# A change to a kernel

A Trainium2 kernel in Tile. Each change is traced through the code before it is run; then its result is given, and at the end why.

## The inputs

From the reference program:

~~~python
kernel_name = 'mk_decoder_postln_d2_seqx_r4_93d3ae'
~~~

The reference program's inputs, by name, type and shape:

~~~text
x: float32 [4, 512, 256]
ctx_1024: float32 [4, 512, 256]
mask_BxSxS2_bk1: bool [4, 512, 512]
L0_attn_fwd_in_proj_w: float32 [1024, 256]
L0_attn_fwd_conv_w: float32 [512, 4]
L0_attn_fwd_conv_b: float32 [512]
L0_attn_fwd_x_proj_w: float32 [48, 512]
L0_attn_fwd_dt_proj_w: float32 [512, 16]
L0_attn_fwd_dt_proj_b: float32 [512]
L0_attn_fwd_A_log: float32 [512, 16]
L0_attn_fwd_D: float32 [512]
L0_attn_fwd_out_proj_w: float32 [256, 512]
L0_attn_bwd_in_proj_w: float32 [1024, 256]
L0_attn_bwd_conv_w: float32 [512, 4]
L0_attn_bwd_conv_b: float32 [512]
L0_attn_bwd_x_proj_w: float32 [48, 512]
L0_attn_bwd_dt_proj_w: float32 [512, 16]
L0_attn_bwd_dt_proj_b: float32 [512]
L0_attn_bwd_A_log: float32 [512, 16]
L0_attn_bwd_D: float32 [512]
L0_attn_bwd_out_proj_w: float32 [256, 512]
L0_attn_ln_gamma: float32 [256]
L0_attn_ln_beta: float32 [256]
L0_xattn_w_q: float32 [16, 256, 64]
L0_xattn_w_k: float32 [16, 256, 64]
L0_xattn_w_v: float32 [16, 256, 64]
L0_xattn_w_o: float32 [1024, 256]
L0_xattn_b_o: float32 [256]
L0_xattn_gamma: float32 [256]
L0_xattn_beta: float32 [256]
L0_ffn_shared_up: float32 [1, 256, 1024]
L0_ffn_shared_down: float32 [1, 1024, 256]
L0_ffn_routed_up: float32 [8, 256, 1024]
L0_ffn_routed_down: float32 [8, 1024, 256]
L0_ffn_router_w: float32 [256, 8]
L1_attn_Wq: float32 [256, 256]
L1_attn_bq: float32 [256]
L1_attn_Wk: float32 [256, 256]
L1_attn_bk: float32 [256]
L1_attn_Wv: float32 [256, 256]
L1_attn_bv: float32 [256]
L1_attn_Wo: float32 [256, 256]
L1_attn_bo: float32 [256]
L1_attn_Wq_lsr: float32 [16, 16, 32]
L1_attn_Wk_lsr: float32 [16, 16, 32]
L1_xattn_W_Q: float32 [16, 256, 16]
L1_xattn_W_K: float32 [16, 256, 16]
L1_xattn_W_V: float32 [16, 256, 16]
L1_xattn_g_w: float32 [256, 256]
L1_xattn_g_b: float32 [256]
L1_xattn_out_w: float32 [256, 256]
L1_xattn_out_b: float32 [256]
L1_ffn_t_emb: float32 [4, 256]
L1_ffn_sw1: float32 [256, 512]
L1_ffn_sb1: float32 [512]
L1_ffn_sw3: float32 [256, 512]
L1_ffn_sb3: float32 [512]
L1_ffn_sw2: float32 [512, 256]
L1_ffn_sb2: float32 [256]
L1_ffn_w1: float32 [8, 256, 256]
L1_ffn_b1: float32 [8, 256]
L1_ffn_w2: float32 [8, 256, 256]
L1_ffn_b2: float32 [8, 256]
~~~

## The kernel

This version passes the check below. Parts that the changes do not touch are left out, as marked.

~~~python
from contextlib import ExitStack
import numpy as np
import concourse.bass as bass
import concourse.tile as tile
from concourse import mybir
from concourse._compat import with_exitstack
F32 = mybir.dt.float32
R32 = mybir.dt.float32r
U8 = mybir.dt.uint8
BF = mybir.dt.bfloat16
U32 = mybir.dt.uint32
I32 = mybir.dt.int32
# ... lines 13 to 16 left out
B, S, D = 4, 512, 256
NT = B * S
P = 128
TB = S // P
# ... lines 21 to 23 left out
NE = 8
# ... lines 25 to 52 left out
def layernorm4(nc, k, y, out, name):
    mv = k.small.tile([P, TB, 2], F32, name="ln_mv")
    for i in range(TB):
        st = k.small.tile([P, 6], F32, name="ln_st")
        nc.vector.bn_stats(st, y[:, i, :])
        nc.vector.bn_aggr(mv[:, i, :], st)
    r = rstd_of(nc, k.small, mv[:, :, 1], TB, k.nhalf, EPS, "ln", k)
    for i in range(TB):
        nc.vector.tensor_scalar(out[:, i, :], y[:, i, :], mv[:, i, 0:1], r[:, i : i + 1], ALU.subtract, ALU.mult)
def to_T(nc, k, x, name, pool, psum, tag, bufs=None, psum_bufs={}, tag_=None):
    xT = pool.tile([P, D // P, S], F32, name=name, tag=tag_ or name, bufs=bufs)
    for c in range(D // P):
        ps = psum.tile([P, S], F32, name=name + "_ps", tag=tag, **psum_bufs)
        for i in range(TB):
            nc.tensor.transpose(ps[:, i * P : (i + 1) * P], x[:, i, c * P : (c + 1) * P], k.ident)
        if c % 2:
            nc.scalar.copy(xT[:, c, :], ps)
# ... lines 70 to 89 left out
def mamba_pre(nc, tc, k, a, b, di, m, big, med, ps, dram):
# ... lines 91 to 94 left out
    src = a["xT"] if di == 0 else a["xTr"]
    nc.sync.dma_start(out=m.xT, in_=src[:, b, :].rearrange("(c p) t -> p c t", p=P))
# ... lines 97 to 119 left out
    nc.scalar.copy(dlb, pd)
# ... lines 121 to 127 left out
    nc.scalar.copy(m.C, pt)
# ... lines 129 to 146 left out
def mamba_scan(nc, tc, k, a, di, m, big, med, ps):
# ... lines 148 to 156 left out
    for n in range(NST + 1):
# ... lines 158 to 161 left out
        for c in range(4):
# ... lines 163 to 174 left out
            if len(late) > 1 or n == NST and c == 3:
                add(*late.pop(0))
# ... lines 177 to 223 left out
def softmax_rows(nc, k, sp, n, bias, scale, smp, small, name, z, bufs=3):
    sm = smp.tile([P, 512], F32, name=name + "_sm", bufs=bufs)
    mx = small.tile([P, 1], F32, name=name + "_mx")
    nc.vector.tensor_tensor_reduce(sm[:, 0:n], sp, bias, -scale, 3.0e38, ALU.add, ALU.min, accum_out=mx)
    nc.scalar.activation(sm[:, 0:n], sm[:, 0:n], AF.Exp, bias=mx, scale=-1.0, accum_out=z)
    return sm
# ... lines 230 to 233 left out
def xattn_keys(nc, k, a, kv, wp, med, ps):
    wk, wv = load_w(nc, wp, a["x_wk"], "x_wk"), load_w(nc, wp, a["x_wv"], "x_wv")
    for b in range(B):
        ctxT = med.tile([P, 2, S], F32, name="x_ctxT")
        nc.sync.dma_start(out=ctxT, in_=a["ctxT"][:, b, :].rearrange("(c p) t -> p c t", p=P))
        for c in range(8):
            pk = ps.tile([P, S], F32, name="x_pk", tag="kv")
# ... lines 241 to 243 left out
            nc.scalar.copy(hi, pk)
# ... lines 245 to 247 left out
            for n, t in enumerate((hi, lo)):
                nc.sync.dma_start(out=kv.k[n, b, c], in_=t.bitcast(F32))
        for i in range(TB):
            v = med.tile([P, 2, S], F32, name="x_vw")
            for c in range(2):
                pv = ps.tile([P, S], F32, name="x_pv", tag="kv")
                for kk in range(2):
                    nc.tensor.matmul(pv, lhsT=ctxT[:, kk, i * P : (i + 1) * P], rhs=wv[:, kk, c * S : (c + 1) * S], start=kk == 0, stop=kk == 1)
                nc.scalar.copy(v[:, c, :], pv)
                yield
            nc.sync.dma_start(out=kv.v[b, i], in_=v.rearrange("p c n -> p (c n)"))
def xattn(nc, tc, k, a, b, kv, xin, big, med, ps, xout):
# ... lines 260 to 264 left out
    cnt = k.small.tile([P, TB], F32, name="x_cnt")
# ... lines 266 to 275 left out
    def values(hg):
        v = big.tile([P, TB, D], F32, name="x_v", bufs=2)
        nc.sync.dma_start(out=v, in_=kv.v[b, :, :, hg * D : (hg + 1) * D].rearrange("i p n -> p i n"))
        return v
    def queries(pair, dst):
# ... lines 281 to 285 left out
        nc.scalar.copy(hi, pq)
# ... lines 287 to 298 left out
    def keys(pair):
        st = []
        for e in range(2):
            t = med.tile([P, S], R32, name="x_sk", bufs=4)
            for half in range(2):
                nc.sync.dma_start(out=t.bitcast(F32)[64 * half : 64 * half + 64, :], in_=kv.k[0, b, pair, 64 * e : 64 * e + 64, :])
            st.append(t)
        lo = med.tile([P, S], R32, name="x_kl", bufs=2)
        nc.sync.dma_start(out=lo.bitcast(F32), in_=kv.k[1, b, pair])
# ... lines 308 to 314 left out
    def settle(pair, z, pa, oT):
        h2 = pair % 2
        nc.vector.reciprocal(z, z)
        nc.vector.tensor_tensor(z, z, bc(cnt, 2, 2), ALU.add)
        kv.mark = z[0:1, 0, 0:1]
        zr = med.tile([P, TB, 2, 64], F32, name="x_zr")
        nc.scalar.copy(zr, z.unsqueeze(3).to_broadcast([P, TB, 2, 64]))
        pz = ps.tile([P, S], F32, name="x_pz", tag="xtp", bufs=2)
        for i in range(TB):
            nc.tensor.transpose(pz[:, i * P : (i + 1) * P], zr[:, i, :, :].rearrange("p h d -> p (h d)"), k.ident)
        zT = med.tile([P, S], F32, name="x_zT", tag="x_zr")
        nc.scalar.copy(zT, pz)
        yield
        nc.vector.tensor_tensor(oT[:, h2, :], pa, zT, ALU.mult)
        if h2:
            wo = wt["x_wo"]
            yield
            yield
            for j in range(2):
                po = ps.tile([P, 2, D], F32, name="x_po", tag="xtp", bufs=2)
                for i in range(2):
                    t0 = (2 * j + i) * P
                    for hh in range(2):
                        nc.tensor.matmul(po[:, i, :], lhsT=oT[:, hh, t0 : t0 + P], rhs=wo[:, hh, :], start=hh == 0, stop=hh == 1)
                nc.vector.tensor_tensor(cb[:, 2 * j : 2 * j + 2, :], po, cb[:, 2 * j : 2 * j + 2, :], ALU.add)
                yield
# ... lines 341 to 343 left out
    for pair in range(8):
# ... lines 345 to 352 left out
        pa = ps.tile([P, S], F32, name="x_pa", tag="xpa", bufs=1)
        z = k.small.tile([P, TB, 2], F32, name="x_z")
        ex, pts = {}, {}
        def score(i, e):
            sp = ps.tile([P, S], F32, name="x_sp", tag="xps", bufs=2)
            r = slice(64 * e, 64 * e + 64)
            qs = cur["q"][e][:, i * P : (i + 1) * P]
            nc.tensor.matmul(sp, lhsT=qs, rhs=cur["k"][e], start=True, stop=False)
            nc.tensor.matmul(sp, lhsT=qs[r, :], rhs=cur["kl"][r, :], start=False, stop=True)
            ex[i, e] = softmax_rows(nc, k, sp, S, mb[:, i, :], 0.125, med, k.small, "x", z[:, i, e : e + 1])
        def turn(i, e):
            tp = ps.tile([P, TB, P], F32, name="x_tp", tag="xtp", bufs=2)
            for j in range(TB):
                nc.tensor.transpose(tp[:, j, :], ex[i, e][:, j * P : (j + 1) * P], k.ident)
            pts[i, e] = med.tile([P, TB, P], F32, name="x_pT", bufs=4)
            nc.scalar.copy(pts[i, e], tp)
        def mix(i):
            for j in range(TB):
                for e in range(2):
                    c0 = h2 * P + e * 64
                    nc.tensor.matmul(pa[e * 64 : e * 64 + 64, i * P : (i + 1) * P], lhsT=v[:, j, c0 : c0 + 64], rhs=pts[i, e][:, j, :], start=j == 0, stop=j == TB - 1, tile_position=(0, e * 64), skip_group_check=True)
        for i in range(TB + 2):
            for e in range(2):
                if i < TB:
                    score(i, e)
                if 1 <= i <= TB:
                    turn(i - 1, e)
# ... lines 380 to 388 left out
            if i >= 2:
                mix(i - 2)
        pend = settle(pair, z, pa, oT)
# ... lines 392 to 395 left out
    mv = k.small.tile([P, TB, 2], F32, name="ln_mv")
    for i in range(TB):
        st = k.small.tile([P, 6], F32, name="ln_st")
        nc.vector.bn_stats(st, cb[:, i, :])
        nc.vector.bn_aggr(mv[:, i, :], st)
    sd = k.small.tile([P, TB], F32, name="x_sd")
    nc.gpsimd.tensor_scalar(sd, mv[:, :, 1], float(D) / (D - 1), None, ALU.mult)
    s2 = k.small.tile([P, TB], F32, name="x_s2")
# ... lines 404 to 406 left out
    z = cb if xout is None else xout
# ... lines 408 to 413 left out
    kv.out = z
def route(nc, k, lg, keep, pool, ps):
# ... lines 416 to 448 left out
    end = pool.tile([P, NE], F32, name="rt_end")
    nc.vector.tensor_tensor_scan(end, k.ones[:, 0:NE], nt, 0.0, ALU.mult, ALU.add)
    st = pool.tile([P, NE], F32, name="rt_st")
    nc.vector.tensor_tensor(st, end, nt, ALU.subtract)
# ... lines 453 to 464 left out
    nc.vector.tensor_tensor(te, bc(end, NTILE, 1), bc(k.iota8[:, 0:NTILE], NE, 2), ALU.is_le)
# ... lines 466 to 471 left out
def ffn_start(nc, k, a, m, wp, shp, xs, x2d):
# ... lines 473 to 476 left out
    m.sup = shp.tile([P, 2, 1024], F32, name="f_sup", tag="w0")
    m.sdn = shp.tile([P, 8, D], F32, name="f_sdn", tag="w1")
def ffn_up(nc, a, m, e, mark):
    t, n = ((m.sup, a["f_sup"]), (m.sdn, a["f_sdn"]))[e] if e < 2 else (m.wu[:, e - 2, :, :], a["f_rup"][e - 2])
    nc.gpsimd.tensor_copy(t[0:1, 0, 0:1], mark)
    nc.sync.dma_start(out=t, in_=n.rearrange("(c p) n -> p c n", p=P))
def ffn(nc, tc, k, a, accd, xs, xrt, yrt, m, wp, keep, med, ps):
# ... lines 484 to 493 left out
    for b in range(B):
        xT = to_T(nc, k, xs[b], "f_xT", med, ps, "fpt", bufs=4, tag_="f_hr")
        pg = ps.tile([P, TB, NE], F32, name="f_pg", tag="fpd")
        for i in range(TB):
            for kk in range(2):
                nc.tensor.matmul(pg[:, i, :], lhsT=xT[:, kk, i * P : (i + 1) * P], rhs=wr[:, kk, :], start=kk == 0, stop=kk == 1)
        nc.vector.tensor_copy(lg[:, b * TB : (b + 1) * TB, :], pg)
# ... lines 501 to 519 left out
    sc = []
    for j in range(NTB):
        for s in range(2):
            g = nc.gpsimd.indirect_dma_start(out=xrt, out_offset=bass.IndirectOffsetOnAxis(ap=m.slot[:, s, j : j + 1], axis=0), in_=xs[j // TB][:, j % TB, :], in_offset=None)
            for o in sc:
                tc.declare_no_dep(g.ins, o, reason="slots are distinct")
            sc.append(g.ins)
# ... lines 527 to 553 left out
    def turn(h):
        hT = med.tile([P, 8, P], F32, name="f_hT", bufs=2)
        for f in range(2):
            ph = ps.tile([P, TB, P], F32, name="f_ph", tag="fht", bufs=2)
            for c in range(4):
                nc.tensor.transpose(ph[:, c, :], h[:, f, c * P : (c + 1) * P], k.ident)
            if f:
                nc.scalar.copy(hT[:, 4 * f : 4 * f + 4, :], ph)
            else:
                nc.vector.tensor_copy(hT[:, 4 * f : 4 * f + 4, :], ph)
        return hT
# ... lines 565 to 574 left out
    for j in range(NTILE):
        hT = turn(h)
# ... lines 577 to 584 left out
def ffn_gather(nc, k, m, accd, yrt, xs, pool):
    for b in range(B):
# ... lines 587 to 615 left out
def attn_weights(nc, k, pool, a):
    w = pool.tile([P, 4, 2, D], F32, name="a_w", tag="w0")
    for i, n in enumerate("qkvo"):
        nc.sync.dma_start(out=w[:, i, :, :], in_=a["a_w" + n].rearrange("(c p) n -> p c n", p=P))
        setattr(k, "a_w" + n, w[:, i, :, :])
    r = pool.tile([P, 1540], F32, name="a_r", tag="w1")
    k.lsr = [r[:, 512 * i : 512 * i + 512].rearrange("p (c n) -> p c n", c=4) for i in range(2)]
    k.a_bv, k.a_bo = r[:, 1024:1280], r[:, 1280:1536]
    k.a_bq, k.a_bk = r[:, 1536:1538], r[:, 1538:1540]
    nc.gpsimd.memset(r[:, 0:1024], 0.0)
    for t, n in zip(k.lsr, ("a_lq", "a_lk")):
        for h in range(NH):
            c, i = h // 8 * 2 + h % 2, h % 8 // 2
            nc.sync.dma_start(out=t[(h % 8) * 16 : (h % 8) * 16 + 16, c, i * 32 : i * 32 + 32], in_=a[n][h])
    for t, n in ((k.a_bv, "a_bv"), (k.a_bo, "a_bo")):
        nc.scalar.dma_start(out=t, in_=a[n].partition_broadcast(P))
    for t, n in ((k.a_bq, "a_bq"), (k.a_bk, "a_bk")):
        nc.sync.dma_start(out=t, in_=a[n].rearrange("(c p) -> p c", p=P))
# ... lines 634 to 647 left out
    k.w2 = pool.tile([P, 8, 2, D], F32, name="g_w2")
    nc.sync.dma_start(out=k.w2, in_=a["g_w2"].rearrange("e (c p) n -> p e c n", p=P))
    nc.vector.tensor_scalar(k.w2, k.w2, 0.25, None, ALU.mult)
    k.gb1 = pool.tile([P, 8, 2], F32, name="g_gb1")
    nc.sync.dma_start(out=k.gb1, in_=a["g_b1"].rearrange("e (c p) -> p e c", p=P))
    k.bias2 = pool.tile([P, 8, D], F32, name="g_bias2")
def glu_bias(nc, k, pool, a):
    b2 = pool.tile([P, 8, D], F32, name="g_b2", bufs=1)
    nc.scalar.dma_start(out=b2, in_=a["g_b2"].partition_broadcast(P))
    for r in range(8):
        ea, eb = (3 * r) % 8, (3 * r + 7) % 8
        nc.gpsimd.tensor_tensor(k.bias2[:, r, :], b2[:, ea, :], b2[:, eb, :], ALU.add)
    nc.vector.tensor_scalar(k.g_b2s, k.g_b2s, 2.0, None, ALU.mult)
    nc.gpsimd.tensor_tensor(k.bias2, k.bias2, bc(k.g_b2s, 8, 1), ALU.add)
    nc.vector.tensor_scalar(k.bias2, k.bias2, 0.25, None, ALU.mult)
def fill_vpad(nc, vp, i, src, bias):
    sv = src.rearrange("p (g e d) -> p g e d", g=8, e=2)
    for e in range(2):
        dst = vp[:, i, :, e, e * 16 : e * 16 + 16]
        if bias is None:
            nc.scalar.copy(dst, sv[:, :, e, :])
        else:
            bv = bias.rearrange("p (g e d) -> p g e d", g=8, e=2)
            nc.vector.tensor_tensor(dst, sv[:, :, e, :], bv[:, :, e, :], ALU.add)
def l1_project(nc, tc, k, x, m, med, ps, dram):
    m.xT = to_T(nc, k, x, "a_xT", med, ps, m.tag, bufs=1)
    yield
    m.d = []
    qTs = []
    for wt, bt, nm in ((k.a_wq, k.a_bq, "q"), (k.a_wk, k.a_bk, "k")):
        qT = med.tile([P, 2, S], F32, name="a_T" + nm, bufs=1)
        qTs.append(qT)
        for c in range(2):
            pq = ps.tile([P, S], F32, name="a_pq", tag=m.tag)
            for kk in range(2):
                nc.tensor.matmul(pq, lhsT=wt[:, kk, c * P : (c + 1) * P], rhs=m.xT[:, kk, :], start=kk == 0, stop=kk == 1)
            nc.scalar.activation(qT[:, c, :], pq, AF.Identity, bias=bt[:, c : c + 1])
            yield
        m.d.append(dram.tile([2, NH, 32, S], F32, name="a_d" + nm))
    for c in range(4):
        for side in range(2):
            pq = ps.tile([P, S], F32, name="a_pq", tag=m.tag)
            nc.tensor.matmul(pq, lhsT=k.lsr[side][:, c, :], rhs=qTs[side][:, c // 2, :], start=True, stop=True)
            hi = med.tile([P, S], R32, name="a_hi", bufs=2)
            nc.scalar.copy(hi, pq)
            lo = med.tile([P, S], R32, name="a_lo", bufs=2)
            nc.vector.tensor_tensor(lo, pq, hi.bitcast(F32), ALU.subtract)
            for n, t in enumerate((hi, lo)):
                nc.sync.dma_start(out=m.d[side][n, 4 * c : 4 * c + 4, :, :].rearrange("r p t -> (r p) t"), in_=t.bitcast(F32))
            yield
def l1_stacks(nc, m, c4, big):
    st = []
    for side, parts in enumerate(((0, 1, 0), (0, 0, 1))):
        t = big.tile([96, 4, S], R32, name="a_s" + "qk"[side], bufs=3)
        for n, part in enumerate(parts):
            nc.sync.dma_start(out=t.bitcast(F32)[32 * n : 32 * n + 32, :, :], in_=m.d[side][part, 4 * c4 : 4 * c4 + 4, :, :].rearrange("r p t -> p r t"))
        st.append(t)
    return st
def l1_values(nc, k, m, ps):
    for j in range(2):
        pv = ps.tile([P, 2, D], F32, name="a_pv", tag=m.tag)
        for i in range(2):
            t0 = (2 * j + i) * P
            for kk in range(2):
                nc.tensor.matmul(pv[:, i, :], lhsT=m.xT[:, kk, t0 : t0 + P], rhs=k.a_wv[:, kk, :], start=kk == 0, stop=kk == 1)
            fill_vpad(nc, m.v, 2 * j + i, pv[:, i, :], k.a_bv)
        yield
def l1_out(nc, k, m, x, ps):
    nc.gpsimd.tensor_tensor(x, x, bc(k.a_bo, TB, 1), ALU.add)
    yield
    for j in range(2):
        two = slice(2 * j, 2 * j + 2)
        po = ps.tile([P, 2, D], F32, name="a_po", tag="pre")
        for i in range(2):
            t0 = (2 * j + i) * P
            for c in range(2):
                nc.tensor.matmul(po[:, i, :], lhsT=m.oT[:, c, t0 : t0 + P], rhs=k.a_wo[:, c, :], start=c == 0, stop=c == 1)
        nc.vector.tensor_tensor(x[:, two, :], po, x[:, two, :], ALU.add)
        yield
    layernorm4(nc, k, x, x, "a_ln")
# ... lines 728 to 752 stand in the diff
        else:
            nc.scalar.copy(pts[r][:, o : o + i + 1, :], tp[:, 0 : i + 1, :])
    def mix(m, c4, i):
        e = c4 % 2
        for j in range(i + 1):
            for r in range(4):
                nc.tensor.matmul(m.pa[32 * r : 32 * r + 32, i * P : (i + 1) * P], lhsT=m.v[:, j, c4 // 2 * 4 + r, e, :], rhs=pts[r][:, i * (i + 1) // 2 + j, :], start=e == 0 and i == 0, stop=e == 1 and i == TB - 1 and j == i, tile_position=(0, 32 * r), skip_group_check=True)
    def settle(m, c8):
        zs = k.small.tile([P, TB, 8], F32, name="a_zs", bufs=2)
        nc.vector.reciprocal(zs, m.z[:, :, c8 * 8 : c8 * 8 + 8])
        zr = med.tile([P, TB, 8, 16], F32, name="a_zr", bufs=1)
        nc.gpsimd.tensor_copy(zr, zs.unsqueeze(3).to_broadcast([P, TB, 8, 16]))
        pz = ps.tile([P, S], F32, name="a_pz", tag="pre")
        for i in range(TB):
            nc.tensor.transpose(pz[:, i * P : (i + 1) * P], zr[:, i, :, :].rearrange("p h d -> p (h d)"), k.ident)
# ... lines 768 to 785 stand in the diff
    nc.vector.tensor_tensor(dst[:, two, :], pp, ct[:, two, :], ALU.mult)
    rt = med.tile([P, 2, D], F32, name="r_rt", bufs=2)
    sw = lambda t: t.rearrange("p i (a t) -> p (i a) t", t=2)
    nc.vector.tensor_tensor(sw(rt), sw(pp)[:, :, ::-1], sw(st[:, two, :]), ALU.mult)
    nc.gpsimd.tensor_tensor(dst[:, two, :], dst[:, two, :], rt, ALU.add)
def ret_proj(nc, ps, src, wt, ip):
    pp = ps.tile([P, 2, D], F32, name="r_pp", tag="rp")
    for i in range(2):
        t0 = (2 * ip + i) * P
        for kk in range(2):
            nc.tensor.matmul(pp[:, i, :], lhsT=src[:, kk, t0 : t0 + P], rhs=wt[:, kk, :], start=kk == 0, stop=kk == 1)
    return pp
def ret_ctx(nc, tc, k, a, b, m, big, med, ps):
    ctxT = med.tile([P, 2, S], F32, name="r_ctxT", bufs=1)
    nc.sync.dma_start(out=ctxT, in_=a["ctxT"][:, b, :].rearrange("(c p) t -> p c t", p=P))
    m.vp = k.r_vpad[b % 2]
    v = big.tile([P, TB, D], F32, name="r_v", bufs=1)
    kx = big.tile([P, TB, D], F32, name="r_kx", bufs=1)
    for ip in range(2):
        pv = ret_proj(nc, ps, ctxT, k.r_wv, ip)
        nc.scalar.copy(v[:, 2 * ip : 2 * ip + 2, :], pv)
        for i in range(2):
            fill_vpad(nc, m.vp, 2 * ip + i, pv[:, i, :], None)
        yield
        rotate(nc, k, med, ret_proj(nc, ps, ctxT, k.r_wk, ip), k.cosk, k.sink, ip, kx)
        yield
    m.kE = big.tile([P, 2, 2, S], F32, name="r_kE", bufs=2)
    m.sb = big.tile([P, 2, TB - 1, P], F32, name="r_sb", bufs=2)
    for c in range(2):
        pt = ps.tile([P, S], F32, name="r_pt", tag="rp")
        for i in range(TB):
            nc.tensor.transpose(pt[:, i * P : (i + 1) * P], kx[:, i, c * P : (c + 1) * P], k.ident)
        nc.scalar.activation(m.kE[:, c, 0, :], pt, AF.Copy, scale=k.eo[:, 0:1])
        nc.scalar.activation(m.kE[:, c, 1, :], pt, AF.Copy, scale=k.eo[:, 1:2])
        yield
        pst = ps.tile([P, TB - 1, P], F32, name="r_pst", tag="rp")
        for i in range(TB - 1):
            nc.tensor.matmul(pst[:, i, :], lhsT=kx[:, i, c * P : (c + 1) * P], rhs=v[:, i, c * P : (c + 1) * P], start=True, stop=True)
        nc.vector.tensor_tensor(m.sb[:, c, :, :], pst, bc(k.bdm, TB - 1, 1), ALU.mult)
        for i in range(1, TB - 1):
            nc.gpsimd.tensor_tensor(m.sb[:, c, i, :], m.sb[:, c, i, :], m.sb[:, c, i - 1, :], ALU.add)
        yield
def ret_query(nc, tc, k, x, m, big, med, ps):
    xT = to_T(nc, k, x, "r_xT", med, ps, "rp", bufs=1)
    yield
    qx = big.tile([P, TB, D], F32, name="r_qx", bufs=1)
    m.gate = big.tile([P, TB, D], F32, name="r_gate", bufs=2)
    for ip in range(2):
        rotate(nc, k, med, ret_proj(nc, ps, xT, k.r_wq, ip), k.cosq, k.sinq, ip, qx)
        yield
        pg = ret_proj(nc, ps, xT, k.r_gw, ip)
        gl = med.tile([P, 2, D], F32, name="r_gl", bufs=1)
        nc.vector.tensor_tensor(gl, pg, bc(k.r_gb, 2, 1), ALU.add)
        th = med.tile([P, 2, D], F32, name="r_th", bufs=1)
        nc.scalar.activation(th, gl, AF.Tanh, scale=0.5)
        nc.vector.scalar_tensor_tensor(m.gate[:, 2 * ip : 2 * ip + 2, :], th, 1.0, gl, ALU.add, ALU.mult)
        yield
    m.qT = big.tile([P, 2, S], F32, name="r_qT", bufs=2)
    for c in range(2):
        pt = ps.tile([P, S], F32, name="r_pt", tag="rp")
        for i in range(TB):
            nc.tensor.transpose(pt[:, i * P : (i + 1) * P], qx[:, i, c * P : (c + 1) * P], k.ident)
        nc.scalar.copy(m.qT[:, c, :], pt)
        yield
def ret_norm(nc, k, x, m, ret, ip, med, ps):
    pn = ps.tile([P, 2, D], F32, name="r_pn", tag="rp")
    for i in range(2):
        for c in range(2):
            nc.tensor.transpose(pn[:, i, c * P : (c + 1) * P], ret[:, c, i * P : (i + 1) * P], k.ident)
    g = lambda t: t.rearrange("p i (h d) -> p (i h) d", d=16)
    mu = k.small.tile([P, 2 * NH], F32, name="r_mu", bufs=2)
    nc.vector.tensor_reduce(mu, g(pn), AX.X, ALU.add)
    nc.vector.tensor_scalar(mu, mu, 1.0 / 16, None, ALU.mult)
    xm = med.tile([P, 2, D], F32, name="r_xm", bufs=2)
    nc.vector.tensor_tensor(g(xm), g(pn), bc(mu, 16, 2), ALU.subtract)
    sq = med.tile([P, 2, D], F32, name="r_sq", bufs=1)
    nc.scalar.activation(sq, xm, AF.Square)
    yield
    va = k.small.tile([P, 2 * NH], F32, name="r_va", bufs=2)
    nc.vector.tensor_reduce(va, g(sq), AX.X, ALU.add)
    nc.gpsimd.tensor_scalar(va, va, 4.0 / 16, 4.0 * EPS, ALU.mult, ALU.add)
    rs = k.small.tile([P, 2 * NH], F32, name="r_rs", bufs=2)
# ... lines 868 to 877 left out
    nc.scalar.copy(yT, pt)
# ... lines 879 to 885 left out
def ret_mix(nc, tc, k, x, m, big, med, ps):
    nc.gpsimd.tensor_tensor(x, x, bc(k.r_ob, TB, 1), ALU.add)
    cells = [(ip, c, g) for ip in range(2) for c in range(2) for g in range(4)]
    norms = []
    sm, pr, ret = {}, {}, {}
    for t in range(len(cells) + 1):
        if t < len(cells):
            ip, c, g = cells[t]
            q = slice(32 * g, 32 * g + 32)
            ss = ps.tile([P, 2, 2, P], F32, name="r_ss", tag="ss")
            for i in range(2):
                t0 = (2 * ip + i) * P
                for e in range(2):
                    nc.tensor.matmul(ss[:, i, e, :], lhsT=m.kE[q, c, e, t0 : t0 + P], rhs=m.qT[q, c, t0 : t0 + P], start=True, stop=True, tile_position=(32 * g, 0))
# ... lines 900 to 902 left out
        if t > 0:
            ip, c, g = cells[t - 1]
            if g == 0:
                pr = ps.tile([P, 2 * P], F32, name="r_pr", tag="pr")
                for n, i in enumerate(i for i in (2 * ip, 2 * ip + 1) if i > 0):
                    o = (i % 2) * P
                    nc.tensor.matmul(pr[:, o : o + P], lhsT=m.sb[:, c, i - 1, :], rhs=m.qT[:, c, i * P : (i + 1) * P], start=n == 0, stop=False, skip_group_check=True)
            for e in range(2):
                for i in range(2):
                    nc.tensor.matmul(pr[32 * g : 32 * g + 32, i * P : (i + 1) * P], lhsT=m.vp[:, 2 * ip + i, c * 4 + g, e, :], rhs=sm[t - 1][:, i, e, :], start=False, stop=e == 1 and i == 1, tile_position=(0, 32 * g), skip_group_check=True)
            if g == 3:
                if c == 0:
                    ret = med.tile([P, 2, 2 * P], F32, name="r_ret", bufs=2)
                nc.scalar.copy(ret[:, c, :], pr)
# ... lines 917 to 925 left out
def l1_ffn(nc, tc, k, b2, xTb, big, med, ps, out):
    N2 = 2 * S
    hs = big.tile([P, 4, N2], F32, name="g_hs", bufs=1)
    for bb in range(2):
        sl = slice(bb * S, bb * S + S)
        for c in range(4):
            p1 = ps.tile([P, S], F32, name="g_p1", tag="aps")
            p3 = ps.tile([P, S], F32, name="g_p3", tag="aps")
            for pp, wt in ((p1, k.g_s1), (p3, k.g_s3)):
                for kk in range(2):
                    nc.tensor.matmul(pp, lhsT=wt[:, kk, c * P : (c + 1) * P], rhs=xTb[:, kk, sl], start=kk == 0, stop=kk == 1)
            ah = med.tile([P, S], F32, name="g_ah")
            nc.scalar.activation(ah, p1, AF.Identity, scale=0.5, bias=k.g_b1h[:, c : c + 1])
            th = med.tile([P, S], F32, name="g_th")
            nc.scalar.activation(th, ah, AF.Tanh)
            nc.vector.scalar_tensor_tensor(ah, th, 1.0, ah, ALU.add, ALU.mult)
            nc.vector.scalar_tensor_tensor(hs[:, c, sl], p3, k.g_b3s[:, c : c + 1], ah, ALU.add, ALU.mult)
    outv = out.rearrange("(g i r) d -> g r i d", g=2, r=8)
    for r in range(8):
        xr = [xTb[:, kk, r::8] for kk in range(2)]
        hr = []
        for e in ((3 * r) % 8, (3 * r + 7) % 8):
            pe = ps.tile([P, 2, P], F32, name="g_pe", tag="aps")
            hh = med.tile([P, 2, P], F32, name="g_hh", bufs=4)
            for f in range(2):
                for kk in range(2):
                    nc.tensor.matmul(pe[:, f, :], lhsT=k.w1[:, e, kk, f * P : (f + 1) * P], rhs=xr[kk], start=kk == 0, stop=kk == 1)
                nc.scalar.activation(hh[:, f, :], pe[:, f, :], AF.Gelu, bias=k.gb1[:, e, f : f + 1])
            hr.append((e, hh))
        py = ps.tile([P, D], F32, name="g_py", tag="aps")
        for c in range(4):
            nc.tensor.matmul(py, lhsT=hs[:, c, r::8], rhs=k.g_s2[:, c, :], start=c == 0, stop=False)
        for kk in range(2):
            nc.tensor.matmul(py[:, kk * P : (kk + 1) * P], lhsT=xr[kk], rhs=k.ident, start=False, stop=False)
        for n, (e, hh) in enumerate(hr):
            for f in range(2):
                nc.tensor.matmul(py, lhsT=hh[:, f, :], rhs=k.w2[:, e, f, :], start=False, stop=n == 1 and f == 1)
        y = med.tile([P, D], F32, name="g_y")
        nc.vector.tensor_tensor(y, py, k.bias2[:, r, :], ALU.add)
        st = k.small.tile([P, 6], F32, name="g_st")
        nc.vector.bn_stats(st, y)
        mv = k.small.tile([P, 2], F32, name="g_mv")
        nc.vector.bn_aggr(mv, st)
        rs = rstd_of(nc, k.small, mv[:, 1:2], 1, k.nhalf, EPS, "g", k)
        nc.vector.tensor_scalar(y, y, mv[:, 0:1], rs, ALU.subtract, ALU.mult)
        nc.sync.dma_start(out=outv[b2, r], in_=y)
@with_exitstack
def body(ctx, tc, a, stage=6, src=None, frm=0):
    nc = tc.nc
    k = K()
    const = ctx.enter_context(tc.tile_pool(name="const", bufs=1))
    for n in ("ident", "rev"):
        t = const.tile([P, P], F32, name="c_" + n)
        nc.sync.dma_start(out=t, in_=a["c_" + n])
        setattr(k, n, t)
    k.nhalf = const.tile([P, 2 * NH], F32, name="nhalf")
    nc.gpsimd.memset(k.nhalf, -0.5)
    k.phalf = const.tile([P, NH], F32, name="phalf")
    nc.gpsimd.memset(k.phalf, 0.5)
    k.ln_g = load_row(nc, const, a["ln_g"], D, "ln_g")
    k.ln_b = load_row(nc, const, a["ln_b"], D, "ln_b")
    dram1 = ctx.enter_context(tc.tile_pool(name="dram1", bufs=1, space=bass.MemoryType.DRAM))
    x2d = dram1.tile([NT, D], F32, name="x2d")
    rows = lambda t, b: t[b * S : (b + 1) * S, :].rearrange("(i p) d -> p i d", p=P)
    outf = a["out"].rearrange("b s d -> (b s) d")
    def drive(g, n):
        for _ in range(n):
            if next(g, False) is False:
                return
    def opener(stack, prefix):
        def pool(name, bufs=1, **kw):
            if kw.get("space") != bass.MemoryType.DRAM:
                kw["reuse_waits"] = "tile"
            return stack.enter_context(tc.tile_pool(name=prefix + name, bufs=bufs, **kw))
        return pool
    end = lambda: iter(())
    def finish(xs):
        for b in range(B):
            nc.sync.dma_start(out=rows(outf, b), in_=xs[b])
    cu, ca = ExitStack(), ExitStack()
    with ExitStack() as c1:
        pool = lambda name, bufs, **kw: c1.enter_context(tc.tile_pool(name=name, bufs=bufs, **kw))
        k.small = pool("small0", 8)
# ... lines 1009 to 1014 stand in the diff
        mstack = ExitStack()
        mpool = opener(mstack, "m")
        right = dict(side="right")
        mwp, mbig, mmed = mpool("w", **right), mpool("big", **right), mpool("med", **right)
        mps = mpool("ps", space=PSUM, **right)
        kstack = ExitStack()
        kpool = opener(kstack, "k")
        kg = xattn_keys(nc, k, a, kv, kpool("w"), kpool("med", 2), kpool("ps", 3, space=PSUM))
        x1, ms = {}, {}
        def pre(it):
            ms[it] = K()
            return mamba_pre(nc, tc, k, a, it // 2, it % 2, ms[it], mbig, mmed, mps, dram)
        def attend(b):
            yield from xattn(nc, tc, k, a, b, kv, x1[b], x.big, x.med, x.ps, xa[b] if b == B - 1 and stage > 2 else None)
            x2 = kv.out
            if b < B - 1 or stage <= 2:
                nc.gpsimd.dma_start(out=rows(outf if stage == 2 else x2d, b), in_=x2)
            yield
        if src is None:
            g0 = pre(0)
            next(g0)
            mamba_weights(nc, tc, k, mwp, a)
            drive(g0, 99)
        else:
            x2d = src
        xs_, out = [], end()
        def step(n):
            while n and xs_:
                if next(xs_[0], False) is False:
                    xs_.pop(0)
                else:
                    n -= 1
        last = 2 * B - 1
        def close(it):
            yield from mamba_out(nc, tc, k, a, it % 2, ms[it], mmed, mps)
            if it % 2:
                b = it // 2
                x1[b] = x.med.tile([P, TB, D], F32, name="x1", bufs=2)
                mamba_post(nc, tc, k, a, b, ms[it - 1].yo, ms[it].yo, mmed, mps, x1[b])
                if stage == 1:
                    nc.sync.dma_start(out=rows(outf, b), in_=x1[b])
                else:
                    xs_.append(attend(b))
            yield
        x = K()
        for it in range(2 * B if src is None else 0):
            nx = pre(it + 1) if it < last else end()
            for n, c in mamba_scan(nc, tc, k, a, it % 2, ms[it], mbig, mmed, mps):
                if c == 0:
                    drive(out, 1)
                if c == 2 and n >= 4:
                    drive(nx, 1)
                if it < 2:
                    drive(kg, 1 if c % 2 else 0)
                elif c != 1:
                    step(1)
            if it == 1:
                drive(kg, 999)
                kstack.close()
                xpool = opener(c1, "x")
                x.big, x.med = xpool("big"), xpool("med")
                x.ps = xpool("ps", space=PSUM)
# ... lines 1077 to 1082 stand in the diff
        small = opener(ctx, "l")("small", 4, side="right")
        shp = opener(ca, "a")("w", side="right")
        fm = K()
# ... lines 1086 to 1092 stand in the diff
            step(1)
            if e < NE + 2 and kv.mark is not old:
                for _ in range(2 if e else 3):
                    if e < NE + 2:
                        ffn_up(nc, a, fm, e, kv.mark)
                        e += 1
                old = kv.mark
    if stage <= 2:
        cu.close()
        return
    if frm >= 3:
        for b in range(B):
            nc.sync.dma_start(out=xa[b], in_=rows(src, b))
    def shared_psum(pool, bufs):
        ps = pool("ps", space=PSUM)
        p = K()
        p.tile = lambda s, d, name, tag: ps.tile(s, d, name=name, tag=tag, bufs=bufs[tag])
        return p
    k.small = small
    xrt = dram1.tile([NTILE * P, D], F32, name="xrt")
    yrt = dram1.tile([NTILE * P, D], F32, name="yrt")
    accd = dram1.tile([NT, D], F32, name="accd")
    keep = opener(ctx, "f")("keep")
    gg = end()
    with ExitStack() as cf:
        if frm < 3:
# ... lines 1119 to 1125 stand in the diff
    ret_weights(nc, k, rpool("w"), a)
    with ExitStack() as c:
        pool = opener(c, "a")
        big, med, adram = pool("big"), pool("med"), pool("dram", 2, space=bass.MemoryType.DRAM)
        psa = shared_psum(pool, {"pre": 2, "asp": 3, "atp": 2, "apa": 1})
        if frm < 3:
            gg = ffn_gather(nc, k, fm, accd, yrt, xa, med)
        if stage == 3:
            drive(gg, 99)
        vpad = make_vpad(nc, pool("v"), "a_vpad", 2)
        st, ms = {}, [K() for _ in range(B)]
        for b in range(B):
            ms[b].v, ms[b].tag = vpad[b % 2], "pre" if b else "asp"
        def project(b):
            if b < B:
                yield from l1_project(nc, tc, k, xa[b], ms[b], med, psa, adram)
                yield from l1_values(nc, k, ms[b], psa)
        def stacks(g):
            if g < 4 * B:
                st[g] = l1_stacks(nc, ms[g // 4], g % 4, big)
        set_consts(nc, k, big, a, (("cmask", S),))
        if frm < 4 and stage > 3:
            drive(gg, 5)
# ... lines 1149 to 1159 stand in the diff
                if q % 2:
                    drive(og, 1)
                else:
                    drive(pg, 1)
                if q % 16 == 1:
                    stacks(n // 16 + 2)
            drive(l1_out(nc, k, ms[B - 1], xa[B - 1], psa), 99)
    ca.close()
    if stage in (3, 4):
        cr.close()
        return finish(xa)
    cg = ExitStack()
    gpool = opener(cg, "g")
    gw = gpool("w", side="right")
    with ExitStack() as c:
        pool = opener(c, "r")
        big, med = pool("big"), pool("med", 2)
        psr = shared_psum(pool, {"rp": 3, "ss": 3, "pr": 2})
        k.r_vpad = make_vpad(nc, pool("v"), "r_vpad", 2)
        ms = [K() for _ in range(B)]
        def lead(b):
            yield from ret_ctx(nc, tc, k, a, b, ms[b], big, med, psr)
            yield from ret_query(nc, tc, k, xa[b], ms[b], big, med, psr)
        if frm < 5:
            drive(lead(0), 99)
        for b in range(B if frm < 5 else 0):
            nx = lead(b + 1) if b + 1 < B else end()
            for _ in ret_mix(nc, tc, k, xa[b], ms[b], big, med, psr):
                drive(nx, 1)
            drive(nx, 99)
            if b == 0:
                glu_weights(nc, k, gw, a)
    cr.close()
    if stage == 5:
        cg.close()
        return finish(xa)
    with cg:
        big, med = gpool("big"), gpool("med", 2)
        psg = shared_psum(gpool, {"aps": 8})
        glu_bias(nc, k, med, a)
        for b2 in range(2):
            xTb = big.tile([P, 2, 2 * S], F32, name="g_xTb", bufs=1)
            for bb in range(2):
                for c in range(2):
                    pt = psg.tile([P, S], F32, name="g_pt", tag="aps")
                    for i in range(TB):
                        nc.tensor.transpose(pt[:, i * P : (i + 1) * P], xa[2 * b2 + bb][:, i, c * P : (c + 1) * P], k.ident)
                    nc.scalar.copy(xTb[:, c, bb * S : bb * S + S], pt)
            l1_ffn(nc, tc, k, b2, xTb, big, med, psg, outf)
def constants():
    c = {}
    c["upper"] = np.triu(np.ones((P, P), np.float32), 1)
    c["ones"] = np.ones((P, P), np.float32)
    full = lambda v: np.ascontiguousarray(np.broadcast_to(np.asarray(v, np.float32), (P, len(v))))
    c["iota8"] = full(np.arange(NTILE))
    c["iota128"] = full(P * np.arange(NTB))
    c["seg"] = full((np.arange(P) % NTB != 0).astype(np.float32))
    c["ident"] = np.eye(P, dtype=np.float32)
    c["rev"] = np.ascontiguousarray(np.eye(P, dtype=np.float32)[::-1])
    i = np.arange(P)
    c["tri"] = (i[:, None] <= i[None, :]).astype(np.float32)
    c["bdm"] = (i[:, None] // 16 == i[None, :] // 16).astype(np.float32)
    c["eo"] = np.stack([(i // 16) % 2 == 0, (i // 16) % 2 == 1], 1).astype(np.float32)
    cm = np.zeros((P, S), np.float32)
    cm[:, S - P :] = np.where(i[None, :] > i[:, None], np.float32(BIG), np.float32(0))
    c["cmask"] = cm
    hd = D // NH
    base = (np.arange(0, hd, 2, dtype=np.float64) + 0.4 * hd) / (1.4 * hd)
    power = np.arange(-(S // 2), S - S // 2, dtype=np.float64)[:, None] / 512.0
    scale = base[None, :] ** power
    freq = 1.0 / 10000.0 ** (np.arange(hd // 2, dtype=np.float64) / (hd // 2))
    ang = np.arange(S, dtype=np.float64)[:, None] * freq[None, :]
    gam = 1.0 - np.exp(np.linspace(np.log(1.0 / 32.0), np.log(1.0 / 512.0), NH))
    dec = gam[None, :] ** np.arange(S, dtype=np.float64)[:, None]
    sgn = np.tile([-1.0, 1.0], hd // 2)
    for nm, sc, dc in (("q", scale, dec), ("k", 1.0 / scale, 1.0 / dec)):
        co = np.repeat(np.cos(ang) * sc, 2, axis=1)
        si = np.repeat(np.sin(ang) * sc, 2, axis=1) * sgn
        c["cos" + nm] = (co[:, None, :] * dc[:, :, None]).reshape(S, D).astype(np.float32)
        c["sin" + nm] = (si[:, None, :] * dc[:, :, None]).reshape(S, D).astype(np.float32)
    return {"c_" + n: v for n, v in c.items()}
def layout(i):
    T = lambda v: np.transpose(np.asarray(v))
    f = lambda n: np.asarray(i[n])
    x, ctx = f("x"), f("ctx_1024")
    d = {
        "x": x,
        "xT": np.transpose(x, (2, 0, 1)),
        "xTr": np.transpose(x[:, ::-1, :], (2, 0, 1)),
        "ctx": ctx,
        "ctxT": np.transpose(ctx, (2, 0, 1)),
# ... lines 1251 to 1264 left out
    heads = lambda v: np.transpose(np.asarray(v), (1, 0, 2)).reshape(D, -1)
# ... lines 1266 to 1285 left out
    return {n: np.ascontiguousarray(v) for n, v in d.items()}
def kernel(**inputs):
# ... lines 1288 to 1294 left out
    a["out"] = nc.dram_tensor("out_0_dram", (B, S, D), F32, kind="ExternalOutput").ap()
# ... lines 1296 to 1299 left out
~~~

## The check

Each version is built for the chip and then run in the instruction-level simulator with its race detector on. The run must end, and the outputs must be finite and agree with the reference within bounds. A version can fail by a data race, a semaphore race, a deadlock, NaN or inf, wrong values, a read of memory that it has not written, or a refusal by the build. The simulator fills memory that was never written with NaN and refuses most reads of bytes that still belong to an earlier tile. Tile gives a tile its slot at its first write; tiles of one tag take their slots in the order in which the code first writes them, while other ready work may be reordered; a deadlock over slots is found when the kernel is built.

## Change 1, to the kernel above

~~~diff
--- before.py
+++ after.py
@@ -728,25 +728,31 @@
     yield
 def l1_heads(nc, tc, k, ms, st, big, med, ps, LAG=2):
     cells = [(b, c4, r, i) for b in range(B) for c4 in range(4) for r in range(4) for i in range(TB)]
-    ex, pts = {}, {}
+    sc, ex, tps, pts = {}, {}, {}, {}
     def score(b, c4, r, i):
         m = ms[b]
         if c4 == r == i == 0:
             m.z = k.small.tile([P, TB, NH], F32, name="a_z", bufs=2)
             m.oT = big.tile([P, 2, S], F32, name="a_oT", bufs=2)
-        h = c4 // 2 * 8 + 2 * r + c4 % 2
         n = (i + 1) * P
         sp = ps.tile([P, S], F32, name="a_sp", tag="asp")
         sq, sk = st[4 * b + c4]
         nc.tensor.matmul(sp[:, 0:n], lhsT=sq[:, r, i * P : (i + 1) * P], rhs=sk[:, r, 0:n], start=True, stop=True)
-        ex[b, c4, r, i] = softmax_rows(nc, k, sp[:, 0:n], n, k.cmask[:, S - n : S], 1.0 / np.sqrt(32.0).item(), med, k.small, "a", m.z[:, i, h : h + 1], bufs=6)
+        sc[b, c4, r, i] = sp
+    def weigh(b, c4, r, i):
+        h = c4 // 2 * 8 + 2 * r + c4 % 2
+        n = (i + 1) * P
+        ex[b, c4, r, i] = softmax_rows(nc, k, sc.pop((b, c4, r, i))[:, 0:n], n, k.cmask[:, S - n : S], 1.0 / np.sqrt(32.0).item(), med, k.small, "a", ms[b].z[:, i, h : h + 1], bufs=6)
     def turn(b, c4, r, i):
-        if i == 0:
-            pts[r] = med.tile([P, 10, P], F32, name="a_pT", bufs=5)
         tp = ps.tile([P, TB, P], F32, name="a_tp", tag="atp")
         e = ex.pop((b, c4, r, i))
         for j in range(i + 1):
             nc.tensor.transpose(tp[:, j, :], e[:, j * P : (j + 1) * P], k.ident)
+        tps[b, c4, r, i] = tp
+    def settle_turn(b, c4, r, i):
+        if i == 0:
+            pts[r] = med.tile([P, 10, P], F32, name="a_pT", bufs=5)
+        tp = tps.pop((b, c4, r, i))
         o = i * (i + 1) // 2
         if i % 2:
             nc.vector.tensor_copy(pts[r][:, o : o + i + 1, :], tp[:, 0 : i + 1, :])
@@ -768,18 +774,24 @@
         zT = med.tile([P, S], F32, name="a_zT", bufs=1)
         nc.scalar.copy(zT, pz)
         nc.vector.tensor_tensor(m.oT[:, c8, :], m.pa, zT, ALU.mult)
-    for t in range(len(cells) + LAG):
-        if t < len(cells):
-            score(*cells[t])
-        if t >= LAG:
-            b, c4, r, i = cells[t - LAG]
-            turn(b, c4, r, i)
-            if r == 3:
-                if c4 % 2 == 0 and i == 0:
-                    ms[b].pa = ps.tile([P, S], F32, name="a_pa", tag="apa")
-                mix(ms[b], c4, i)
-                if c4 % 2 and i == TB - 1:
-                    settle(ms[b], c4 // 2)
+    D0, D1, D2, D3 = LAG
+    for t in range(len(cells) + D3):
+        at = lambda d: cells[t - d] if 0 <= t - d < len(cells) else None
+        if at(0):
+            score(*at(0))
+        if at(D0):
+            weigh(*at(D0))
+        if at(D1):
+            turn(*at(D1))
+        if at(D2):
+            settle_turn(*at(D2))
+        if at(D3) and at(D3)[2] == 3:
+            b, c4, r, i = at(D3)
+            if c4 % 2 == 0 and i == 0:
+                ms[b].pa = ps.tile([P, S], F32, name="a_pa", tag="apa")
+            mix(ms[b], c4, i)
+            if c4 % 2 and i == TB - 1:
+                settle(ms[b], c4 // 2)
         yield t
 def rotate(nc, k, med, pp, ct, st, ip, dst):
     two = slice(2 * ip, 2 * ip + 2)
@@ -1009,6 +1021,7 @@
         wp = pool("w0", 1)
         dram = pool("dram", 2, space=bass.MemoryType.DRAM)
         kv = K()
+        kv.mark = None
         kv.k = dram1.tile([2, B, 8, P, S], F32, name="kvk")
         kv.v = dram1.tile([B, TB, P, 1024], F32, name="kvv")
         xattn_weights(nc, k, wp, a)
@@ -1077,6 +1090,7 @@
             drive(nx, 99)
             out = close(it)
         drive(out, 99)
+        kstack.close()
         mstack.close()
         xp = ctx.enter_context(tc.tile_pool(name="xp", bufs=1, side="right", reuse_waits="tile"))
         xa = [xp.tile([P, TB, D], F32, name=f"xa{b}") for b in range(B)]
@@ -1086,7 +1100,7 @@
         ffn_start(nc, k, a, fm, opener(cu, "f")("up", side="right"), shp, xa, x2d)
         while len(xs_) > 1:
             step(1)
-        for b in range(B - 1):
+        for b in range(B - 1 if src is None else 0):
             nc.gpsimd.dma_start(out=xa[b], in_=rows(x2d, b))
         old, e = kv.mark, 0
         while xs_:
@@ -1119,7 +1133,7 @@
             fpool = opener(cf, "f")
             fg = ffn(nc, tc, k, a, accd, xa, xrt, yrt, fm, fpool("down"), keep, fpool("med"), fpool("ps", 2, space=PSUM))
             drive(fg, 99)
-            attn_weights(nc, k, shp, a)
+        attn_weights(nc, k, shp, a)
     cu.close()
     cr = ExitStack()
     rpool = opener(cr, "r")
@@ -1149,11 +1163,11 @@
             drive(project(0), 99)
             stacks(0)
             stacks(1)
-            pg, og, LAG = end(), end(), 2
+            pg, og, LAG = end(), end(), (1, 4, 5, 6)
             for n in l1_heads(nc, tc, k, ms, st, big, med, psa, LAG):
                 b, q = divmod(n, 64)
                 drive(gg, 1 if n % 2 else 0)
-                if q == LAG and b > 0:
+                if q == LAG[3] and b > 0:
                     og = l1_out(nc, k, ms[b - 1], xa[b - 1], psa)
                 if q == 12:
                     pg = project(b + 1)
~~~

### Trace

1. Hunks in order, effect only.
 - `l1_heads`: the two-stage body becomes `score`, `weigh`, `turn`, `settle_turn`, `mix`. It touches PSUM tags asp (3), atp (2), apa (1), SBUF `a_sm` (6), `a_pT` (5), and the dicts `sc`, `ex`, `tps`, `pts`.
 - Driver loop: four delays `D0, D1, D2, D3 = LAG`, and `len(cells) + D3` trips.
 - `kv.mark = None` at creation of `kv`.
 - A second `kstack.close()` before `mstack.close()`.
 - The loop loading `xa` from `x2d` becomes conditional on `src is None`.
 - `attn_weights` moves out one indent.
 - `LAG` becomes `(1, 4, 5, 6)`, and `q == LAG` becomes `q == LAG[3]`.

2. Trip order. Trip t runs score(t), weigh(t-1), turn(t-4), settle_turn(t-5), mix for cell t-6 if its r is 3. `at` returns a non-empty tuple or None, so cell (0,0,0,0) counts as true. Trip 0 runs score 0 only. Trip 1 runs score 1 and weigh 0. Trip 4 adds turn 0, trip 5 settle_turn 0, and trip 6 looks at cell 0 for mix. The last trip is 256+6-1 = 261, with cell 255 in mix.

3. Do the three asp banks suffice? score(t) reuses the slot of cell t-3, whose only reader, the softmax in weigh, was issued on trip t-2. At t=3 the slot of cell 0 was read on trip 1. The code issues that read before the new write, so no slot cycle arises. `sc.pop((b, c4, r, i))` takes the key that score stored one trip earlier.

4. Do two atp banks suffice? turn on trip t writes cell t-4 into the slot of cell t-6, which settle_turn read on trip t-1. At t=6, turn(2) follows settle_turn(0) from trip 5. It closes by issue order in the code plus the slot release.

5. `a_sm` with `bufs=6`: weigh on trip t writes cell t-1 over cell t-7, whose transposes were issued on trip t-3. The `z` column is `ms[b].z`, created in `score` at `c4 == r == i == 0` one trip before weigh needs it. Operands are as before: VectorE reads one PSUM input `sp` with the SBUF mask, and ScalarE then works on `sm` in SBUF.

6. `pts` is a dict keyed by r alone. Does any mix still need the old `pts[0]` when the next group replaces it? Cells run with i innermost, then r, then c4. Group 0 is cells 0 to 15, with (r=3, i=3) at cell 15. Cell 16 is (b=0, c4=1, r=0, i=0).
 - Trip 18: mix of cell 12 (i=0); settle_turn handles cell 13. `pts[0..3]` are the tiles of cells 0, 4, 8, 12. Blocks read are 0 of each, all written.
 - Trip 19: mix of cell 13 (i=1); settle_turn(14). Blocks 1 and 2 of each tile, all written.
 - Trip 20: mix of cell 14 (i=2); settle_turn(15). Blocks 3 to 5, all written.
 - Trip 21: settle_turn handles cell 21-5 = 16, so `if i == 0:` runs `pts[r] = med.tile([P, 10, P], F32, name="a_pT", bufs=5)` with r = 0. Then o = 0 and only block 0 of this new tile is written, by `nc.scalar.copy(pts[r][:, o : o + i + 1, :], ...)`.
 - Still on trip 21, after that: `if at(D3) and at(D3)[2] == 3` has cell 15, so mix(ms[0], 0, 3) runs. For r=0 its right operand is `pts[r][:, i * (i + 1) // 2 + j, :]`, blocks 6, 7, 8, 9 of `pts[0]`.

7. Which tile is that? The lookup happens when the Python line runs, and the dict entry was replaced earlier in the same trip. So the matmuls name the fifth `a_pT` tile, of which only block 0 is written. Blocks 6 to 9 get their first write in settle_turn(19), which is cell (c4=1, r=0, i=3), on trip 24. Program order places the read first, so Tile's dependency tracking can only make the later write wait for the read; it cannot supply the data.

8. Did the former code have this? There `turn` of cell 15 and mix of cell 15 stood in the same trip, and cell 16 was turned one trip later. Replacement therefore always came after the last use. The difference D3 - D2 = 1 with settle_turn ahead of mix is what creates the overlap. The fifth buffer does not help, since the old tile is merely no longer named.

9. What lies in those bytes? The first four `a_pT` tiles hold four slots, and the new tile takes the fifth. Its blocks 6 to 9, 128 columns of 4 bytes each per partition, have had no write from this tile. The `med` pool opens after other pools have closed, so the bytes may belong to an earlier tile or be untouched; the pool layout is not printed. Either case is a read the simulator does not accept as valid data. A middle case, cell 31 on trip 37, repeats it with a slot that held an earlier `a_pT` tile. Only the last group escapes: on trip 261, t-5 = 256 is outside the cells.

10. Is a slot deadlock met first? The sixth tile, pts[1] of the second group (cell 20, trip 25), reuses the slot of the old pts[0], whose last reader is now mix i=2 on trip 20. The seventh takes the old pts[1], last read on trip 21. All readers precede the writers in the code, so no cycle appears.

11. apa with one buffer: pa for c4=2 is first written by mix of cell 44 on trip 50; settle after cell 31 read the old pa on trip 37. For `q == LAG[3]`, the settle of batch b-1's last cell runs on trip 64b+5, and `og` starts at q=6, after it. Trips 256 to 261 have b=4 with q from 0 to 5, so `l1_out` for batch 3 is not started twice.

12. `project(b + 1)` starts at q=12 and fills `vpad[(b + 1) % 2]`, last used by batch b-1's mix at q=5. `stacks` at q%16 == 1 replaces group g-1, whose scores ended on trip 16g-1.

13. Remaining hunks, on the default `src=None, frm=0`: the second `kstack.close()` follows the one at `it == 1` on an emptied ExitStack and does nothing. `range(B - 1 if src is None else 0)` gives 3 as before. `attn_weights` still runs after `drive(fg, 99)` inside `cf`. `kv.mark` is overwritten by `settle` in `xattn` whenever that runs.

14. Weighing. One fault stands, and it is fixed by Python order, independent of schedule: trip 21 multiplies by blocks 6 to 9 of an `a_pT` tile that nothing has written. The expected first sign is a refused read of unwritten or foreign bytes; should the simulator let it through, NaN or wrong attention sums would follow.

Verdict before the run: it reads memory that it has not written, or goes out of bounds (chance of passing: 3 in 100).

### Result

The version read memory that it had not written, or went out of bounds.

~~~text
RuntimeError: Attempt to read data for sbuf tensor a_pT_17696 (id: 3064) accessed memory that's potentially conflicting with
  - f_wu_12537 (line 476, id: 2344)
~~~

## Trying a fix

Steps 6, 7 and 9 of the trace found this fault. The refused read is of `a_pT_17696` (id 3064), and its bytes still belong to `f_wu_12537` (id 2344, line 476). The repair must run `mix` before `settle_turn` rebinds `pts[0]`; swapping them keeps every delay.

~~~diff
--- before.py
+++ after.py
@@ -784,6 +784,4 @@
         if at(D1):
             turn(*at(D1))
-        if at(D2):
-            settle_turn(*at(D2))
         if at(D3) and at(D3)[2] == 3:
             b, c4, r, i = at(D3)
@@ -793,4 +791,6 @@
             if c4 % 2 and i == TB - 1:
                 settle(ms[b], c4 // 2)
+        if at(D2):
+            settle_turn(*at(D2))
         yield t
 def rotate(nc, k, med, pp, ct, st, ip, dst):
~~~

On trip 21 `mix` of cell 15 now reads the old `pts[0]` before cell 16 replaces it. Its newest operand, blocks 6 to 9 of `pts[3]`, was written by `settle_turn(15)` on trip 20. The turn of cell t-4 still follows the copy of cell t-6 on trip t-1, so two atp banks suffice, and five `a_pT` slots still hold. No buffer is added. The remaining risk is a later fault in code that is not printed. Chance of passing: 90 in 100.

The patched version passed the check.

The pass confirms that `mix` on the old tiles before `pts[r]` is rebound removes the refused read; the patched version was not run on a chip. It cures the fault and gives up none of the four delays. In the try, "The repair must run `mix` before" is too strong: by the code, keeping the tiles under a key of `(b, c4, r)` in place of `r` would also close it, with the order and the delays unchanged. No run tested any other hunk alone.

## Why change 1 failed

The rule comes from the code and the message: a Python lookup uses the tile stored at that moment, and most reads of an earlier tile's bytes as the new tile's data, this matmul's among them, are refused. In the passing kernel `turn` and `mix` shared one delay, so cell 16 was turned a trip after the mix of cell 15. By the code a chip would be harmed (not run): the matmuls would multiply by unrelated bytes.

The trace in hindsight. Steps 6 and 7 decided it, and both hold on recount. Step 9 left open whether the bytes were foreign or untouched, because the pool layout is not printed; the message settles it as foreign. Step 8's point that the fifth buffer does not help agrees with the repair, which changes the order and keeps `bufs=5`. In the patched version the old `pts[0]` is last read on trip 21, not on trip 20 as in step 10, still before its slot is written again on trip 25. The slot counts of steps 3, 4 and 5 hold, and the pass with `(1, 4, 5, 6)` agrees with them. No second fault showed.

To carry over. When a software pipeline splits a producer from its consumer, check for each tile kept under a Python name or dict key whether that name or key is reassigned, in program order, before the delayed consumer looks it up; extra buffers do not help a name already replaced.
